# Fused AdaLN, attention and LoRA-MoE kernel: ordering on the vector engine between the last weight splits and the first convolution sums

A Trainium2 kernel in raw Bass, reviewed for correctness before it was run.

## The reference

~~~python
import numpy as np
import jax
import jax.numpy as jnp
def _softmax(x, axis=-1):
    return jax.nn.softmax(x, axis=axis)
def _gelu(x):
    return jax.nn.gelu(x, approximate=True)
def _silu(x):
    return jax.nn.silu(x)
def _sigmoid(x):
    return jax.nn.sigmoid(x)
def _layernorm(x, axis=-1, eps=1e-05):
    m = jnp.mean(x, axis=axis, keepdims=True)
    v = jnp.var(x, axis=axis, keepdims=True)
    return (x - m) / jnp.sqrt(v + eps)
def _scatter_add(tgt, idx, src, axis=0):
    return tgt.at[idx].add(src)
def _segment_sum(src, seg, n):
    return jax.ops.segment_sum(src, seg, n)
kernel_name = 'mk_adaln_attn_ffn_d1_seqx_r4_1d57a6'
def setup_inputs(seed: int=0):
    np.random.seed(seed)
    _w = jnp.asarray
    def _rec_inputs():
        import jax
        import jax.numpy as jnp
        _rk = jax.random.key(seed)
        x = -0.000125 + 0.9999 * jax.random.normal(jax.random.fold_in(_rk, 1), (32, 64, 1024), jnp.float32)
        _lenS = 64 - jax.random.randint(jax.random.fold_in(_rk, 7), (32,), 0, max(1, 64 // 4) + 1, jnp.int32)
        _lenS2 = 64 - jax.random.randint(jax.random.fold_in(_rk, 8), (32,), 0, max(1, 64 // 4) + 1, jnp.int32)
        cond_128 = 0.0061147 + 1.02565 * jax.random.normal(jax.random.fold_in(_rk, 11), (32, 128), jnp.float32)
        fside_S_0 = -0.022604 + 0.987366 * jax.random.normal(jax.random.fold_in(_rk, 12), (64,), jnp.float32)
        return (x, cond_128, fside_S_0)
    x, cond_128, fside_S_0 = _rec_inputs()
    def _L0_cond_setup():
        import jax, jax.numpy as jnp
        import numpy as np
        K = 8
        T = 1.0
        D_EMBD = 128
        IN_C = 64
        OUT_C = 64
        BS = 32
        H = 1024
        HID = 128
        key = jax.random.key(seed)
        ks = jax.random.split(key, 10)
        s = lambda fan_in: 1.0 / np.sqrt(fan_in)
        return {'x': jax.random.normal(ks[0], (BS, IN_C, H), dtype=jnp.float32), 'embedding': jax.random.normal(ks[1], (BS, D_EMBD), dtype=jnp.float32), 'W0': jax.random.normal(ks[2], (D_EMBD, HID), dtype=jnp.float32) * s(D_EMBD), 'b0': jnp.zeros((HID,), dtype=jnp.float32), 'W1': jax.random.normal(ks[3], (HID, HID), dtype=jnp.float32) * s(HID), 'b1': jnp.zeros((HID,), dtype=jnp.float32), 'W2': jax.random.normal(ks[4], (HID, K), dtype=jnp.float32) * s(HID), 'b2': jnp.zeros((K,), dtype=jnp.float32), 'weight': jax.random.normal(ks[5], (K, OUT_C, IN_C, 1), dtype=jnp.float32) * s(IN_C), 'bias_k': jax.random.normal(ks[6], (K, OUT_C), dtype=jnp.float32) * 0.1}
    _L0_cond_all = _L0_cond_setup()
    _L0_cond_in = {k: v for k, v in _L0_cond_all.items() if k in ('W0', 'b0', 'W1', 'b1', 'W2', 'b2', 'weight', 'bias_k')}
    del _L0_cond_all
    def _L0_attn_setup():
        import math
        import jax, jax.numpy as jnp
        import numpy as np
        NUM_HEADS = 32
        HIDDEN = 1024
        HEAD_DIM = HIDDEN // NUM_HEADS
        NEG_INF = -1e+30
        def _alibi_slopes(n: int) -> jnp.ndarray:
            cp2 = 2 ** math.floor(math.log2(n))
            base = 2.0 ** (-2.0 ** (-(math.log2(cp2) - 3)))
            slopes = base ** np.arange(1, cp2 + 1, dtype=np.float64)
            if cp2 != n:
                extra_base = 2.0 ** (-2.0 ** (-(math.log2(2 * cp2) - 3)))
                rem = min(cp2, n - cp2)
                extra = extra_base ** np.arange(1, 1 + 2 * rem, 2, dtype=np.float64)
                slopes = np.concatenate([slopes, extra])
            return jnp.asarray(slopes, dtype=jnp.float32)
        key = jax.random.key(seed)
        k1, k2, k3 = jax.random.split(key, 3)
        B, S = (2, 512)
        hidden_states = jax.random.normal(k1, (B, S, HIDDEN), dtype=jnp.float32)
        Wqkv = jax.random.normal(k2, (HIDDEN, NUM_HEADS * HEAD_DIM + 2 * HEAD_DIM), dtype=jnp.float32) * 0.02
        Wo = jax.random.normal(k3, (HIDDEN, HIDDEN), dtype=jnp.float32) * 0.02
        return {'hidden_states': hidden_states, 'Wqkv': Wqkv, 'Wo': Wo}
    _L0_attn_all = _L0_attn_setup()
    _L0_attn_in = {k: v for k, v in _L0_attn_all.items() if k in ('Wqkv', 'Wo')}
    del _L0_attn_all
    def _L0_cond2_setup():
        import jax, jax.numpy as jnp
        import numpy as np
        from jax import lax
        N, C_IN, L = (32, 64, 1024)
        C_OUT, K, GROUPS = (64, 9, 4)
        C_DIM, PAD, STRIDE = (128, 4, 1)
        key = jax.random.key(seed)
        k1, k2, k3, k4, k5 = jax.random.split(key, 5)
        x = jax.random.normal(k1, (N, C_IN, L), dtype=jnp.float32)
        c = jax.random.normal(k2, (N, C_DIM), dtype=jnp.float32)
        weight = jax.random.normal(k3, (C_OUT, C_IN // GROUPS, K), dtype=jnp.float32)
        c_weight = jax.random.normal(k4, (C_OUT, C_DIM), dtype=jnp.float32)
        bias = jax.random.normal(k5, (C_OUT,), dtype=jnp.float32)
        return {'x': x, 'c': c, 'weight': weight, 'c_weight': c_weight, 'bias': bias}
    _L0_cond2_all = _L0_cond2_setup()
    _L0_cond2_in = {k: v for k, v in _L0_cond2_all.items() if k in ('weight', 'c_weight')}
    del _L0_cond2_all
    def _L0_ffn_setup():
        import jax, jax.numpy as jnp
        import numpy as np
        B, S, IN, OUT = (4, 512, 1024, 1024)
        E, K, R = (8, 2, 16)
        CAP_FACTOR = 3.0
        ALPHA = 1.0 / R
        LN_EPS = 1e-05
        key = jax.random.key(seed)
        ks = jax.random.split(key, 6)
        return {'x': jax.random.normal(ks[0], (B, S, IN), dtype=jnp.float32), 'weight': jax.random.normal(ks[1], (OUT, IN), dtype=jnp.float32) * 0.02, 'lora_A': jax.random.normal(ks[2], (E, IN, R), dtype=jnp.float32) / np.sqrt(R), 'lora_B': jax.random.normal(ks[3], (E, R, OUT), dtype=jnp.float32) * 0.02, 'gw1': jax.random.normal(ks[4], (4 * E, IN), dtype=jnp.float32) * 0.02, 'gb1': jnp.zeros((4 * E,), dtype=jnp.float32), 'ln_gamma': jnp.ones((4 * E,), dtype=jnp.float32), 'ln_beta': jnp.zeros((4 * E,), dtype=jnp.float32), 'gw2': jax.random.normal(ks[5], (E, 4 * E), dtype=jnp.float32) * 0.02, 'gb2': jnp.zeros((E,), dtype=jnp.float32)}
    _L0_ffn_all = _L0_ffn_setup()
    _L0_ffn_in = {k: v for k, v in _L0_ffn_all.items() if k in ('weight', 'lora_A', 'lora_B', 'gw1', 'gb1', 'ln_gamma', 'ln_beta', 'gw2', 'gb2')}
    del _L0_ffn_all
    return {'x': x, 'cond_128': cond_128, 'fside_S_0': fside_S_0, 'L0_cond_W0': _L0_cond_in['W0'], 'L0_cond_b0': _L0_cond_in['b0'], 'L0_cond_W1': _L0_cond_in['W1'], 'L0_cond_b1': _L0_cond_in['b1'], 'L0_cond_W2': _L0_cond_in['W2'], 'L0_cond_b2': _L0_cond_in['b2'], 'L0_cond_weight': _L0_cond_in['weight'], 'L0_cond_bias_k': _L0_cond_in['bias_k'], 'L0_attn_Wqkv': _L0_attn_in['Wqkv'], 'L0_attn_Wo': _L0_attn_in['Wo'], 'L0_cond2_weight': _L0_cond2_in['weight'], 'L0_cond2_c_weight': _L0_cond2_in['c_weight'], 'L0_ffn_weight': _L0_ffn_in['weight'], 'L0_ffn_lora_A': _L0_ffn_in['lora_A'], 'L0_ffn_lora_B': _L0_ffn_in['lora_B'], 'L0_ffn_gw1': _L0_ffn_in['gw1'], 'L0_ffn_gb1': _L0_ffn_in['gb1'], 'L0_ffn_ln_gamma': _L0_ffn_in['ln_gamma'], 'L0_ffn_ln_beta': _L0_ffn_in['ln_beta'], 'L0_ffn_gw2': _L0_ffn_in['gw2'], 'L0_ffn_gb2': _L0_ffn_in['gb2']}
def reference(x, cond_128, fside_S_0, L0_cond_W0, L0_cond_b0, L0_cond_W1, L0_cond_b1, L0_cond_W2, L0_cond_b2, L0_cond_weight, L0_cond_bias_k, L0_attn_Wqkv, L0_attn_Wo, L0_cond2_weight, L0_cond2_c_weight, L0_ffn_weight, L0_ffn_lora_A, L0_ffn_lora_B, L0_ffn_gw1, L0_ffn_gb1, L0_ffn_ln_gamma, L0_ffn_ln_beta, L0_ffn_gw2, L0_ffn_gb2):
    import jax
    import jax.numpy as jnp
    def _L0_cond_ref(x, embedding, W0, b0, W1, b1, W2, b2, weight, bias_k):
        import jax, jax.numpy as jnp
        import numpy as np
        K = 8
        T = 1.0
        D_EMBD = 128
        IN_C = 64
        OUT_C = 64
        BS = 32
        H = 1024
        HID = 128
        h = jax.nn.gelu(embedding @ W0 + b0, approximate=False)
        h = jax.nn.gelu(h @ W1 + b1, approximate=False)
        att = jax.nn.softmax((h @ W2 + b2) / T, axis=-1)
        agg_w = jnp.einsum('bk,koi->boi', att, weight[..., 0])
        agg_b = att @ bias_k
        out = jnp.einsum('boi,bih->boh', agg_w, x) + agg_b[:, :, None]
        return out
    def _L0_attn_ref(hidden_states, Wqkv, Wo):
        import math
        import jax, jax.numpy as jnp
        import numpy as np
        NUM_HEADS = 32
        HIDDEN = 1024
        HEAD_DIM = HIDDEN // NUM_HEADS
        NEG_INF = -1e+30
        def _alibi_slopes(n: int) -> jnp.ndarray:
            cp2 = 2 ** math.floor(math.log2(n))
            base = 2.0 ** (-2.0 ** (-(math.log2(cp2) - 3)))
            slopes = base ** np.arange(1, cp2 + 1, dtype=np.float64)
            if cp2 != n:
                extra_base = 2.0 ** (-2.0 ** (-(math.log2(2 * cp2) - 3)))
                rem = min(cp2, n - cp2)
                extra = extra_base ** np.arange(1, 1 + 2 * rem, 2, dtype=np.float64)
                slopes = np.concatenate([slopes, extra])
            return jnp.asarray(slopes, dtype=jnp.float32)
        B, S, H = hidden_states.shape
        nH, d = (NUM_HEADS, HEAD_DIM)
        scale = d ** (-0.5)
        qkv = hidden_states @ Wqkv
        q = qkv[..., :nH * d].reshape(B, S, nH, d)
        k = qkv[..., nH * d:nH * d + d]
        v = qkv[..., nH * d + d:]
        scores = jnp.einsum('bqhd,bkd->bhqk', q, k) * scale
        pos_q = jnp.arange(S)[:, None]
        pos_k = jnp.arange(S)[None, :]
        slopes = _alibi_slopes(nH)
        alibi = slopes[:, None, None] * (pos_k - pos_q).astype(jnp.float32)
        causal = pos_k <= pos_q
        scores = jnp.where(causal[None, None], scores + alibi[None], NEG_INF)
        probs = jax.nn.softmax(scores, axis=-1)
        attn = jnp.einsum('bhqk,bkd->bqhd', probs, v).reshape(B, S, H)
        return attn @ Wo
    def _L0_cond2_ref(x, c, weight, c_weight, bias):
        import jax, jax.numpy as jnp
        import numpy as np
        from jax import lax
        N, C_IN, L = (32, 64, 1024)
        C_OUT, K, GROUPS = (64, 9, 4)
        C_DIM, PAD, STRIDE = (128, 4, 1)
        out = lax.conv_general_dilated(x, weight, window_strides=(STRIDE,), padding=[(PAD, PAD)], dimension_numbers=('NCH', 'OIH', 'NCH'), feature_group_count=GROUPS)
        ctx = jnp.einsum('nd,od->no', c, c_weight)
        out = out + ctx[:, :, None] + bias[None, :, None]
        return out
    def _L0_ffn_ref(x, weight, lora_A, lora_B, gw1, gb1, ln_gamma, ln_beta, gw2, gb2):
        import jax, jax.numpy as jnp
        import numpy as np
        B, S, IN, OUT = (4, 512, 1024, 1024)
        E, K, R = (8, 2, 16)
        CAP_FACTOR = 3.0
        ALPHA = 1.0 / R
        LN_EPS = 1e-05
        orig_shape = x.shape
        xf = x.reshape(-1, orig_shape[-1])
        N = xf.shape[0]
        capacity = int(CAP_FACTOR * N / E)
        h = xf @ gw1.T + gb1
        mu = jnp.mean(h, axis=-1, keepdims=True)
        var = jnp.mean((h - mu) ** 2, axis=-1, keepdims=True)
        h = (h - mu) * jax.lax.rsqrt(var + LN_EPS) * ln_gamma + ln_beta
        h = jax.nn.relu(h)
        gates = h @ gw2.T + gb2
        top_v, top_i = jax.lax.top_k(gates, K)
        top_g = jax.nn.softmax(top_v, axis=-1)
        onehot = (top_i[..., None] == jnp.arange(E)).astype(xf.dtype)
        counts = onehot.sum(axis=0)
        allowed = (counts <= capacity).astype(xf.dtype)
        w = jnp.einsum('nke,nk,ke->ne', onehot, top_g, allowed)
        main = xf @ weight.T
        tmp = jnp.einsum('ni,eir->enr', xf, lora_A)
        tmp = tmp * w.T[:, :, None]
        lora = jnp.einsum('enr,ero->no', tmp, lora_B) * ALPHA
        out = main + lora
        return out.reshape(*orig_shape[:-1], weight.shape[0])
    x = x + _L0_attn_ref(_L0_cond_ref(x, cond_128, L0_cond_W0, L0_cond_b0, L0_cond_W1, L0_cond_b1, L0_cond_W2, L0_cond_b2, L0_cond_weight, L0_cond_bias_k), L0_attn_Wqkv, L0_attn_Wo)
    x = x + _L0_ffn_ref(_L0_cond2_ref(x, cond_128, L0_cond2_weight, L0_cond2_c_weight, fside_S_0), L0_ffn_weight, L0_ffn_lora_A, L0_ffn_lora_B, L0_ffn_gw1, L0_ffn_gb1, L0_ffn_ln_gamma, L0_ffn_ln_beta, L0_ffn_gw2, L0_ffn_gb2)
    return x
_drawn_inputs = setup_inputs
def setup_inputs(seed=0):
    import zlib
    import numpy as np
    out = dict(_drawn_inputs(seed))
    spreads = {'L0_cond_b0': (0.0, 0.8),
     'L0_cond_b1': (0.0, 2.0),
     'L0_cond_b2': (0.0, 2.0),
     'L0_ffn_gb1': (0.0, 2.0),
     'L0_ffn_ln_gamma': (1.0, 0.6),
     'L0_ffn_ln_beta': (0.0, 0.575),
     'L0_ffn_gb2': (0.0, 0.314)}
    factors = {'L0_cond_W0': 4.787,
     'L0_cond_W1': 4.411,
     'L0_cond_W2': 4.19,
     'L0_cond_bias_k': 7.667,
     'L0_ffn_gw2': 2.68}
    for name, (base, spread) in spreads.items():
        noise = np.random.default_rng([zlib.crc32(name.encode()), seed]).standard_normal(out[name].shape)
        drawn = base * np.exp(spread * noise) if base else spread * noise
        out[name] = jnp.asarray(drawn.astype(out[name].dtype))
    for name, factor in factors.items():
        out[name] = (out[name] * factor).astype(out[name].dtype)
    return out
~~~

## The kernel before

This version failed with a data race:

~~~text
RaceCondition: Single-core race (core 0)
WRITE(cv) without proper synchronization with prior op READ(spare) which is DVE instruction #481, but this WRITE is only synchronized with DVE instructions through #475.
Prior Instruction I-2419 : DVE TensorTensor wait:S[w_hi_done]>=23 out=[dt.float32r@wd_lo_set+6144:[[8192, 128], [1, 1024]]] in=[dt.float32@spare_set:[[1024, 128], [1, 1024]], dt.float32@wd_hi_set+6144:[[8192, 128], [1, 1024]]] op=AluOpType.subtract  update:S[w_lo_done]++1
Current Instruction I-2424 : DVE TensorTensor wait:S[ld_ctx0]>=16 out=[dt.float32@cv_set:[[2048, 128], [128, 8], [1, 64]]] in=[dt.float32@bank6_set:[[512, 128], [16, 8], [128, 4], [1, 16]], dt.float32@ctxb_set:[[256, 128], [0, 8], [1, 64]]] op=AluOpType.add 
~~~

Parts that the change does not touch are left out, as marked.

~~~python
from contextlib import ExitStack
import numpy as np
import concourse.bass as bass
from concourse import mybir
F32 = mybir.dt.float32
F32R = mybir.dt.float32r
ALU = mybir.AluOpType
ACT = mybir.ActivationFunctionType
AX = mybir.AxisListType
P = 128
BS, CH, L = 32, 64, 1024
PAIRS = BS // 2
KC = L // P
NH, HD = 32, 32
QKV = NH * HD + 2 * HD
EX = 8
R = 16
GH = 4 * EX
LG = EX * R + GH
TAPS, PH = 9, 8
LP = L // PH
GROUPS = 4
GC = CH // GROUPS
Y_CUT = 416
N_TOK = BS * CH
CAPACITY = int(3.0 * N_TOK / EX)
XC = PH * (LP + 1)
HALF = 1024
NEG = -1e30
COND1 = BS + 2 * (P + 1)
COND2 = 2 * EX + 4 * CH
COND_ATT = 4
COND_ROWS = 8
COND_AGG = 5
GP = 4
GATE_PARTS = (7, 15, 27, 32)
# ... lines 37 to 39 left out
def build(nc, xt, xp, cond1_d, cond2_d, c_w, wq, wkv, wo, tab, ident_d,
          conv_w, ffn_w, lg_w, lora_b, gate_c, out):
    agg_d = nc.dram_tensor("agg_d", (BS, CH, CH), F32, kind="Internal").ap()
    aggb_d = nc.dram_tensor("aggb_d", (PAIRS, P), F32, kind="Internal").ap()
    ctxb_d = nc.dram_tensor("ctxb_d", (PAIRS, P), F32, kind="Internal").ap()
    x1_d = nc.dram_tensor("x1_d", (PAIRS, P, XC), F32, kind="Internal").ap()
    ctx = ExitStack()
    with ctx:
        def sb(name, shape, dt=F32, stack=ctx):
            return stack.enter_context(nc.sbuf_tensor(name, shape, dt))
        def sem(name):
            return ctx.enter_context(nc.semaphore(name))
# ... lines 52 to 154 left out
        PLACE = [0, 1, 2, 3, 4, 5, 0, 1] + [6, 0, 1, 10, 11, 6, 0, 1] + [0, 7, 9, 8, 0, 7, 9, 8]
# ... lines 156 to 159 left out
        slot = [ctx.enter_context(nc.psum_tensor(f"slot{i}", [P, HALF], F32)) for i in range(3)]
        bank6 = ctx.enter_context(nc.psum_tensor("bank6", [P, 512], F32))
        bank7 = ctx.enter_context(nc.psum_tensor("bank7", [P, 512], F32))
# ... lines 163 to 168 left out
        agg_copied = sem("agg_copied")
        w_hi_done, w_lo_done, w_sum_done = sem("w_hi_done"), sem("w_lo_done"), sem("w_sum_done")
        wsum_kv, cs_psum, cs_ready = sem("wsum_kv"), sem("cs_psum"), sem("cs_ready")
        wkv_hi_done, wkv_lo_done, kv_ready = sem("wkv_hi_done"), sem("wkv_lo_done"), sem("kv_ready")
# ... lines 173 to 189 left out
        LAST = PAIRS - 1
# ... lines 191 to 197 left out
        def _(sp):
# ... lines 199 to 203 left out
            def stage_in(n, src):
                m = before_in_place(n)
                if m is not None:
                    sp.wait_ge(w_hi_done, m + 1)
                    sp.wait_ge(w_lo_done, m + 1)
                    if m < KC:
                        sp.wait_ge(w_sum_done, m + 1)
# ... lines 211 to 255 left out
            sp.wait_ge(w_hi_done, 2 * KC)
            sp.wait_ge(w_lo_done, 2 * KC)
            residual(0)
            next_x(3)
# ... lines 260 to 290 left out
            sp.wait_ge(w_hi_done, 2 * KC + 5)
            sp.wait_ge(w_lo_done, 2 * KC + 5)
            sp.dma_start(stage[:], lora_b).then_inc(ld_lb, 16)
            sp.wait_ge(conv_psum, 1)
# ... lines 295 to 325 left out
        def _(pe):
# ... lines 327 to 413 left out
            def chunk_split(c):
                pe.wait_ge(w_hi_done, c + 1)
                pe.wait_ge(w_lo_done, c + 1)
            pe.wait_ge(wkv_hi_done, 1)
            pe.wait_ge(wkv_lo_done, 1)
# ... lines 419 to 709 left out
            weigh(1, 1)
            with pool.Fori(1, PAIRS // 2) as i:
                for u in range(2):
                    conv_low(2 * i + u, u)
                    weigh(2 * i + u, u)
        @block.vector
        def _(dve):
            def cond(ins, value):
                ins.then_inc(cond_dve, 1)
                dve.wait_ge(cond_dve, value)
            dve.wait_ge(cond_pe, 3)
            dve.wait_ge(ld_cond2, 16)
            cond(dve.tensor_tensor(att[:], bank7[0:BS, 64:64 + EX], b2_sb, ALU.add), 1)
            cond(dve.tensor_reduce(att_s[:, 0:1], att[:], AX.X, ALU.max, negate=True), 2)
            dve.wait_ge(cond_act, 3)
            cond(dve.reciprocal(att_s[:, 2:3], att_s[:, 1:2]), 3)
            cond(dve.tensor_scalar(att[:], att[:], att_s[:, 2:3], None, ALU.mult), COND_ATT)
            dve.wait_ge(cond_pe, 4)
            cond(dve.tensor_copy(att_t[:], bank7[0:EX, 128:128 + BS]), COND_ATT + 1)
            dve.wait_ge(cond_pe, COND_AGG)
            dve.tensor_copy(rows[:, 0, :], bank7[0:BS, 192:192 + CH]).then_inc(cond_dve, 1)
            dve.tensor_copy(rows[:, 1, :], bank7[0:BS, 320:320 + CH]).then_inc(cond_dve, 1)
            dve.tensor_copy(aggb_c[:], bank7[:, 256:256 + BS]).then_inc(cond_dve, 1)
            def split_lo(n, dst_hi, dst_lo, c):
                dve.wait_ge(w_hi_done, n + 1)
                dve.tensor_tensor(dst_lo[:, c, 0:L], places[PLACE[n]], dst_hi[:, c, 0:L].bitcast(F32), ALU.subtract
                                  ).then_inc(w_lo_done, 1)
            dve.wait_ge(wkv_hi_done, 1)
            dve.tensor_tensor(wq_lo[:, :, L:QKV], wkv_sb[:], wq_hi[:, :, L:QKV].bitcast(F32), ALU.subtract
                              ).then_inc(wkv_lo_done, 1)
            split_lo(0, wq_hi, wq_lo, 0)
            split_lo(1, wq_hi, wq_lo, 1)
            for c in range(2, KC):
                split_lo(c, wq_hi, wq_lo, c)
            dve.tensor_reduce(wsum[:, L:QKV], wkv_sb[:].rearrange("p c n -> p n c"), AX.X, ALU.add).then_inc(wsum_kv, 1)
            dve.wait_ge(wsum_kv, 1)
            dve.tensor_copy(wsumk4[:], wsum[:, L:L + HD].unsqueeze(1).to_broadcast([P, 4, HD])).then_inc(wsum_kv, 1)
            dve.wait_ge(cs_psum, 1)
            dve.tensor_copy(cs_q[:], bank7[:, 128:128 + KC + 1]).then_inc(cs_ready, 1)
            dve.tensor_copy(cs_v[:], bank7[:, 160:160 + HD]).then_inc(cs_ready, 1)
            dve.wait_ge(cs_ready, 2)
            def mixed_q(n):
                dve.wait_ge(qt_psum, n + 1)
                dve.wait_ge(ld_aggb, 16 * (n + 1))
                for j in range(4):
                    q = slice(32 * j, 32 * j + 32)
                    dve.scalar_tensor_tensor(
                        out=bdk[q, :, j, :], in0=aggb[q, :].rearrange("p (b k) -> p b k", b=2),
                        scalar=cs_q[q, KC:KC + 1], in1=bank6[q, 2 * P:3 * P].rearrange("p (b k) -> p b k", b=2),
                        op0=ALU.mult, op1=ALU.add)
                for c in range(KC):
                    m = dve.scalar_tensor_tensor(out=qt[:, c, :], in0=aggb[:], scalar=cs_q[:, c:c + 1],
                                                 in1=slot[2][:, P * c:P * c + P], op0=ALU.mult, op1=ALU.add)
                    if c == KC // 2 - 1:
                        m.then_inc(k_ready, 1)
                m.then_inc(qt_ready, 1)
            def mixed_v(n):
                dve.wait_ge(vv_psum, n + 1)
                dve.tensor_copy(aggb_p[:], aggb_c[:, bass.ds(2 * n, 2)]).then_inc(aggb_picked, 1)
                dve.wait_ge(aggb_picked, n + 1)
                for b in range(2):
                    for r in range(2):
                        q = slice(CH * r, CH * r + CH)
                        last = dve.scalar_tensor_tensor(
                            out=bdv[q, b, HD * r:HD * r + HD], in0=cs_v[q, :], scalar=aggb_p[q, b:b + 1],
                            in1=bank7[q, HD * b:HD * b + HD], op0=ALU.mult, op1=ALU.add)
                last.then_inc(bdv_ready, 1)
            dve.wait_ge(zeroed, 4)
            dve.wait_ge(cond_dve, COND_ROWS)
            dve.wait_ge(ld_late, 16)
            mixed_q(0)
            mixed_v(0)
            def softmax_parts(i):
                for hh in range(2):
                    half = sc[:, 16 * hh:16 * hh + 16, :]
                    dve.wait_ge(score_psum, 2 * i + hh + 1)
                    dve.scalar_tensor_tensor(out=half, in0=slot[hh][:].rearrange("p (h k) -> p h k", h=16),
                                             scalar=HD ** -0.5, in1=tab_sb[:, 16 * hh:16 * hh + 16, :],
                                             op0=ALU.mult, op1=ALU.add).then_inc(score_ready, 1)
                    dve.wait_ge(score_ready, 2 * i + hh + 1)
                    dve.tensor_reduce(mx[:, 16 * hh:16 * hh + 16], half, AX.X, ALU.max).then_inc(max_ready, 1)
                for hh in range(2):
                    half = sc[:, 16 * hh:16 * hh + 16, :]
                    dve.wait_ge(exp_ready, 2 * i + hh + 1)
                    dve.tensor_reduce(sm[:, 16 * hh:16 * hh + 16], half, AX.X, ALU.add).then_inc(sum_ready, 1)
                    dve.wait_ge(sum_ready, 2 * i + hh + 1)
                    dve.reciprocal(rs[:, 16 * hh:16 * hh + 16], sm[:, 16 * hh:16 * hh + 16]).then_inc(rsum_ready, 1)
            def residual(n, s=1):
                dve.wait_ge(wo_psum, n + 1)
                dve.wait_ge(ld_xres, 16 * (n + 1))
                for h in range(2):
                    m = dve.tensor_tensor(in_blocks(xres, h), product(s, h), in_blocks(xres, h), ALU.add)
                m.then_inc(x1_ready, 1)
            def at_low(i):
                dve.wait_ge(at_hi_ready, i + 1)
                split = "p c (b t) -> p b c t"
                dve.tensor_tensor(at_lo[:, :, :].rearrange(split, b=2),
                                  slot[2][:].rearrange("p (b c t) -> p b c t", b=2, c=KC),
                                  at_hi[:, :, :].bitcast(F32).rearrange(split, b=2), ALU.subtract
                                  ).then_inc(at_lo_ready, 1)
            softmax_parts(0)
            for c in range(5):
                split_lo(KC + c, wo_hi, wo_lo, c)
            mixed_q(1)
            at_low(0)
            mixed_v(1)
            softmax_parts(1)
            for c in range(5, KC):
                split_lo(KC + c, wo_hi, wo_lo, c)
            mixed_q(2)
            residual(0)
            at_low(1)
            mixed_v(2)
            with dve.Fori(2, LAST - 1) as i:
                softmax_parts(i)
                mixed_q(i + 1)
                residual(i - 1)
                at_low(i)
                mixed_v(i + 1)
            softmax_parts(LAST - 1)
            mixed_q(LAST)
            for c in range(4):
                split_lo(2 * KC + c, wd_hi, wd_lo, c)
            residual(LAST - 2)
            at_low(LAST - 1)
            mixed_v(LAST)
            softmax_parts(LAST)
            for c in range(4, KC):
                split_lo(2 * KC + c, wd_hi, wd_lo, c)
                if c == 5:
                    residual(LAST - 1, 2)
            def conv_sum(n, u, parts=None):
                dve.wait_ge(conv_psum, n + 1)
                dve.wait_ge(ld_ctx[u], 16 * (n // 2 + 1))
                wait_past(dve, cv_kept, n - 1)
                wait_past(dve, lg_psum, n - 1)
                for k, t in enumerate(parts):
                    w = t.shape[1] // PH
                    m = dve.tensor_tensor(cv[:, u, :, w * k:w * k + w].rearrange("p c (g t) -> p c g t", t=GC),
                                          t.rearrange("p (g c t) -> p c g t", c=PH, t=GC),
                                          ctxb[:, u, w * k:w * k + w].rearrange("p (c g t) -> p c g t", c=1, t=GC)
                                          .to_broadcast([P, KC, w // GC, GC]), ALU.add)
                m.then_inc(cv_ready, 1)
            gb1, gamma, beta = (gc[:, GH * t:GH * t + GH].unsqueeze(1).to_broadcast([P, GP, GH]) for t in range(3))
            at = 3 * GH
            gw2 = gc[:, at:at + EX * GH].rearrange("p (a e h) -> p a e h", a=1, e=EX).to_broadcast([P, GP, EX, GH])
            at += EX * GH
            gb2 = gc[:, at:at + EX].unsqueeze(1).to_broadcast([P, GP, EX])
            rank = gc[:, at + EX:at + 2 * EX].unsqueeze(1).to_broadcast([P, GP, EX])
            mean, var, std, rstd, gap, gap_e, top1, top2 = (g_s[:, t, :] for t in range(8))
            def by(v, n):
                return v.unsqueeze(2).to_broadcast([P, GP, n])
            def gate(g, part):
                steps = [(0, *GATE_PARTS)[part]]
                def step(ins):
                    steps[0] += 1
                    ins.then_inc(gate_dve, 1)
                    dve.wait_ge(gate_dve, GATE_PARTS[3] * g + steps[0])
                tt = dve.tensor_tensor
                if part == 0:
                    dve.wait_ge(lg_ready, GP * g + GP)
                    step(tt(g_h[:], lg_all[:, bass.ds(GP * g, GP), EX * R:LG], gb1, ALU.add))
                    step(dve.tensor_reduce(mean, g_h[:], AX.X, ALU.add))
                    step(dve.tensor_scalar(mean, mean, 1.0 / GH, None, ALU.mult))
                    step(tt(g_h[:], g_h[:], by(mean, GH), ALU.subtract))
                    step(tt(g_sq[:], g_h[:], g_h[:], ALU.mult))
                    step(dve.tensor_reduce(var, g_sq[:], AX.X, ALU.add))
                    step(dve.tensor_scalar(var, var, 1.0 / GH, 1e-5, ALU.mult, ALU.add))
                if part == 1:
                    dve.wait_ge(gate_act, 2 * g + 1)
                    step(dve.reciprocal(rstd, std))
                    step(tt(g_h[:], g_h[:], by(rstd, GH), ALU.mult))
                    step(tt(g_h[:], g_h[:], gamma, ALU.mult))
                    step(tt(g_h[:], g_h[:], beta, ALU.add))
                    step(dve.tensor_scalar(g_h[:], g_h[:], 0.0, None, ALU.max))
                    step(tt(g_prod[:], g_h[:].unsqueeze(2).to_broadcast([P, GP, EX, GH]), gw2, ALU.mult))
                    step(dve.tensor_reduce(gates[:], g_prod[:], AX.X, ALU.add))
                    step(tt(gates[:], gates[:], gb2, ALU.add))
                if part == 2:
                    for k, top in enumerate((top1, top2)):
                        step(dve.tensor_reduce(top, gates[:], AX.X, ALU.max))
                        step(tt(cand[:], gates[:], by(top, EX), ALU.is_equal))
                        step(tt(cand[:], cand[:], rank, ALU.mult))
                        step(dve.tensor_reduce(mean, cand[:], AX.X, ALU.max))
                        step(tt(hot1[:, k, :, :], cand[:], by(mean, EX), ALU.is_equal))
                        if k == 0:
                            step(dve.scalar_tensor_tensor(out=gates[:], in0=hot1[:, 0, :, :], scalar=-3e38, in1=gates[:],
                                                          op0=ALU.mult, op1=ALU.add))
                    step(tt(gap, top2, top1, ALU.subtract))
                if part == 3:
                    dve.wait_ge(gate_act, 2 * g + 2)
                    step(dve.tensor_scalar(mean, gap_e, 1.0, None, ALU.add))
                    step(dve.reciprocal(top1, mean))
                    step(dve.tensor_scalar(top1, top1, 1.0 / R, None, ALU.mult))
                    step(tt(top2, top1, gap_e, ALU.mult))
                    dve.tensor_copy(hot[:, :, bass.ds(GP * g, GP), :], hot1[:])
                    for k, top in enumerate((top1, top2)):
                        last = tt(whot[:, k, bass.ds(GP * g, GP), :], hot1[:, k, :, :], by(top, EX), ALU.mult)
                    step(last)
                assert steps[0] == GATE_PARTS[part], steps
            conv_sum(0, 0, (bank6[:], bank7[:]))
            at_low(LAST)
            conv_sum(1, 1, (slot[0][:],))
            residual(LAST)
            evens, odds = (slot[2][:],), (slot[0][:],)
            for n in range(2, 6):
                conv_sum(n, n % 2, (evens, odds)[n % 2])
                if n == 2:
                    dve.wait_ge(lb_hi_ready, 1)
                    dve.tensor_tensor(lb_lo[:], stage[:], lb_hi[:].bitcast(F32), ALU.subtract).then_inc(lb_lo_ready, 1)
            dve.wait_ge(ld_gc, 16)
            def group(g, last=False):
                for part in range(4):
                    gate(g, part)
                    if not (last and part >= 2):
                        conv_sum(GP * g + GP + 2 + part, part % 2, (evens, odds)[part % 2])
            with dve.Fori(0, PAIRS // GP - 2) as g:
                group(g)
            group(PAIRS // GP - 2, True)
            dve.memset(ones_c[:], 1.0)
            for part in range(4):
                gate(PAIRS // GP - 1, part)
            for k in range(2):
                last = dve.tensor_reduce(cnt[:, k, :], hot[:, k, :, :].rearrange("p n e -> p e n"), AX.X, ALU.add)
            last.then_inc(cnt_hot, 1)
            dve.wait_ge(cnt_psum, 1)
            dve.tensor_scalar(allow[:], bank6[:, 256:256 + 2 * EX].rearrange("p (k e) -> p k e", k=2),
                              float(CAPACITY), None, ALU.is_le).then_inc(routed, 1)
            dve.wait_ge(routed, 1)
            dve.tensor_tensor(whot[:], whot[:], allow[:].unsqueeze(2).to_broadcast([P, 2, PAIRS, EX]), ALU.mult
                              ).then_inc(routed, 1)
            dve.wait_ge(routed, 2)
            dve.tensor_tensor(wmix[:], whot[:, 0, :, :], whot[:, 1, :, :], ALU.add).then_inc(wmix_ready, 1)
            def turned_low(n, u):
                dve.wait_ge(tt_hi_ready, n + 1)
                dve.tensor_tensor(tt_lo[:, u, :], (bank6, bank7)[u][:, 0:P], tt_hi[:, u, :].bitcast(F32), ALU.subtract
                                  ).then_inc(tt_lo_ready, 1)
            def out_sum(i, u, s):
                dve.wait_ge(lora_psum, 2 * i + u + 1)
                dve.wait_ge(ld_x1r[u], 16 * (i + 1))
                for h in range(2):
                    t = in_blocks(x1r[:, u, :, :], h)
                    m = dve.tensor_tensor(t, product(s, h), t, ALU.add)
                m.then_inc(out_ready, 1)
            turned_low(0, 0)
            turned_low(1, 1)
            out_sum(0, 0, 2)
            out_sum(0, 1, 1)
            with dve.Fori(1, PAIRS // 2) as i:
                for u in range(2):
                    turned_low(2 * i + u, u)
                    out_sum(i, u, u)
def _phased(a):
    return a.reshape(*a.shape[:-1], LP, PH).swapaxes(-1, -2).reshape(a.shape)
def _blocked(a):
    p = _phased(a)
    return np.roll(p.reshape(*a.shape[:-1], PH, LP), PH // 2, -2).reshape(a.shape)
def _layout(i):
    x = np.asarray(i["x"], np.float32)
    rows = x.reshape(PAIRS, P, L)
    a = {}
    a["xt"] = rows.reshape(PAIRS, P, KC, P).transpose(0, 3, 2, 1)
    xp = np.zeros((PAIRS, P, PH, LP + 1), np.float32)
    blocked = _blocked(rows).reshape(PAIRS, P, PH, LP)
    xp[:, :, :PH // 2, 1:], xp[:, :, PH // 2:, :LP] = blocked[:, :, :PH // 2], blocked[:, :, PH // 2:]
    a["xp"] = xp.reshape(PAIRS, P, XC)
    emb_t = i["cond_128"].T
    a["cond1_d"] = np.concatenate([emb_t, i["L0_cond_W0"], i["L0_cond_b0"].reshape(P, 1),
                                   i["L0_cond_W1"], i["L0_cond_b1"].reshape(P, 1)], 1)
    rest = (i["L0_cond_W2"], np.tile(i["L0_cond_b2"], (BS, 1)), i["L0_cond_bias_k"], i["L0_cond_bias_k"],
            i["L0_cond2_c_weight"].T, i["fside_S_0"].reshape(1, CH))
    a["cond2_d"] = np.concatenate([np.pad(m, ((0, P - m.shape[0]), (0, 0))) for m in rest], 1)
    a["c_w"] = i["L0_cond_weight"][..., 0].transpose(0, 2, 1).reshape(EX, CH * CH)
    wqkv = i["L0_attn_Wqkv"].reshape(KC, P, QKV)
    a["wq"] = wqkv[:, :, :L]
    a["wkv"] = wqkv[:, :, L:].transpose(1, 0, 2)
    a["wo"] = _blocked(i["L0_attn_Wo"]).reshape(KC, P, L)
    slopes = ((2.0 ** -0.25) ** np.arange(1, NH + 1, dtype=np.float64)).astype(np.float32)
    q, k = np.arange(CH)[:, None, None], np.arange(CH)[None, None, :]
    tab = np.where(k <= q, slopes[None, :, None] * (k - q).astype(np.float32), np.float32(NEG))
    a["tab"] = np.concatenate([tab, tab]).astype(np.float32)
    a["ident_d"] = np.eye(P, dtype=np.float32)
    w = i["L0_cond2_weight"]
    cw = np.zeros((GC, PH, GROUPS, 2, PH, GC), np.float32)
    for s in range(2):
        for qi in range(PH):
            for po in range(PH):
                t = PH * s + qi - po
                if 0 <= t < TAPS:
                    for g in range(GROUPS):
                        cw[:, qi, g, s, po, :] = w[GC * g:GC * g + GC, :, t].T
    a["conv_w"] = cw.reshape(P, GROUPS, 2, P)
    def in_rows(m):
        return m.reshape(LP, PH, -1)
    a["ffn_w"] = in_rows(_blocked(i["L0_ffn_weight"].T)).transpose(1, 0, 2)
    lora_a = i["L0_ffn_lora_A"].transpose(1, 0, 2).reshape(L, EX * R)
    a["lg_w"] = in_rows(np.concatenate([lora_a, i["L0_ffn_gw1"].T], 1))
    a["lora_b"] = _blocked(i["L0_ffn_lora_B"].reshape(EX * R, L))
    a["gate_c"] = np.tile(np.concatenate([i["L0_ffn_gb1"], i["L0_ffn_ln_gamma"], i["L0_ffn_ln_beta"],
                                          i["L0_ffn_gw2"].reshape(-1), i["L0_ffn_gb2"],
                                          np.arange(EX, 0, -1).astype(np.float32)]), (P, 1))
    return {k: np.ascontiguousarray(v) for k, v in a.items()}
def kernel(**inputs):
    import concourse.bacc as _bacc
    from concourse.bass_utils import run_bass_kernel_spmd as _run
    host = _layout({k: np.asarray(v) for k, v in inputs.items()})
    nc = _bacc.Bacc("TRN2", target_bir_lowering=False, num_devices=1)
    arrays, args = {}, {}
    for name, a in host.items():
        arrays[f"in_{name}"] = a
        args[name] = nc.dram_tensor(f"in_{name}", a.shape, mybir.dt.from_np(a.dtype), kind="ExternalInput").ap()
    out = nc.dram_tensor("out_0", (PAIRS, P, XC), F32, kind="ExternalOutput").ap()
    build(nc, out=out, **args)
    r = _run(nc, [arrays], core_ids=[0]).results[0]["out_0"]
    r = r.reshape(BS * CH, PH, LP + 1).swapaxes(1, 2).reshape(BS * CH, XC)
    return np.ascontiguousarray(r[:, PH // 2:PH // 2 + L]).reshape(BS, CH, L)
~~~

## The change

The vector engine writes the low halves of the three large weight matrices chunk by chunk, using borrowed buffers as staging for the last matrix. It then adds the context to the convolution result in `cv`, which shares memory with one of those staging buffers, `spare`. The change makes the vector engine wait until all `3 * KC` low-half subtractions have completed before the first convolution sum. The later sums, the gate and the output stage stay as they were.

~~~diff
--- before.py
+++ after.py
@@ -906,8 +906,9 @@
                     for k, top in enumerate((top1, top2)):
                         last = tt(whot[:, k, bass.ds(GP * g, GP), :], hot1[:, k, :, :], by(top, EX), ALU.mult)
                     step(last)
                 assert steps[0] == GATE_PARTS[part], steps
+            dve.wait_ge(w_lo_done, 3 * KC)
             conv_sum(0, 0, (bank6[:], bank7[:]))
             at_low(LAST)
             conv_sum(1, 1, (slot[0][:],))
             residual(LAST)
~~~

## The check

The check is the build for the chip, then a run in the instruction-level simulator with its race detector on. The run must end, and the outputs must be finite and agree with the reference within bounds. The ways it can end:

A. it passes
B. a data race: two accesses to the same memory (SBUF, PSUM or DRAM) that nothing orders, a PSUM bank conflict among them
C. a semaphore race: a wait that different increments can meet, or an increment or clear that is not ordered with a wait and can change what the wait sees
D. deadlock or hang: instructions wait on each other for ever, whether the build finds the cycle, the simulator stops, or the run times out
E. NaN or inf turns up in an output or on the way
F. wrong values: finite, but they differ from the reference by more than the check allows
G. a read of memory that was never written or still holds another tile's data, or an access out of bounds
H. the build refuses the kernel: no space, an operand or instruction that the hardware rules do not allow, or a check of the builder such as low-precision accumulation
I. the chip stops the program with an error

## The review, before the run

**The reported pair.** The earlier access reads `spare_set`, writes `wd_lo` at offset 6144 and waits for `w_hi_done>=23`. That is `split_lo(22, ...)`, chunk 6 of the third matrix, with `PLACE[22]` equal to 9. The later access is the first instruction of `conv_sum(0, 0, (bank6[:], bank7[:]))`. The waits before it, the one on `conv_psum` included, carried vector-engine progress only to #475, so #481 was still open. Issue order alone does not close this. The Trainium skill's VectorE page says consecutive vector instructions do not order their data without a semaphore.

**Count of the new wait.** `KC = L // P = 8`, so the threshold is 24. `w_lo_done` is raised in the shown vector code only by `split_lo`, once per call.
- First matrix: n = 0, 1, then 2..7, giving 8.
- Second matrix: c = 0..4 after `softmax_parts(0)` and 5..7 after `softmax_parts(1)`, giving 16.
- Third matrix: c = 0..3 after `mixed_q(LAST)` and 4..7 after `softmax_parts(LAST)`, giving 24.

No call lies inside a `Fori`. The value 24 is reached exactly when n = 23 completes, and no partial set of increments can meet it.

**What it covers.** The detector states progress as a prefix ("through #475"). The wait on n = 23 therefore covers n = 22, both `residual(LAST - 1, 2)` instructions and everything earlier on this engine. If the second half of `cv` overlies place 7 or 8, `conv_sum(1, 1, ...)` is covered too, since it comes later in program order.

**Other readers of the staging places.** The engine that writes the high halves raises `w_hi_done`. `split_lo(23)` waits for 24 of it, so those reads are ordered before `cv` is written. The loads into `spare` precede the high split through the same chain.

**Deadlock.** All 24 increments come from earlier instructions of the same queue, so the wait adds no cross-engine edge. The old run had already issued past them.

**Stage reuse.** `lora_b` goes into `stage` after both semaphores reach `2 * KC + 5 = 21`. If place 0 is `stage`, its last use is n = 20, so the count fits.

**Later `cv` reuse.** `conv_sum(n)` uses half `n % 2` and calls `wait_past` on `cv_kept` and `lg_psum` with n-1. The PE can reach `lg_psum` only after `cv_ready`, so the chain also orders the engine's own earlier write.

**Loop trips.** Explicit sums are 0..5. `group(0)` and `group(1)` give 6..13, and `group(2, True)` gives 14 and 15, for 16 in all. Gate steps are 7, 8, 12 and 5, matching `GATE_PARTS` 7, 15, 27, 32. Each `step` waits on its own count, and the unstepped `hot` copy is followed by a stepped instruction.

**PSUM.** `conv_sum(0)` reads bank6 and bank7 after `conv_psum`. `at_low(LAST)` reads slot 2 after `at_hi_ready`, and `residual(LAST)` reads slot 1 after `wo_psum`. The change does not move these.

**Numerics.** No arithmetic changes. Ties are broken by `rank` running from 8 down to 1, which picks the lowest index as `top_k` does. The `-3e38` mask stays finite. The weights `1/R/(1+e)` and `e` times that match the softmax with `ALPHA`.

**Least trusted.** The overlay map and the SP, PE and Pool code are left out. The old run stopped at the first `cv` write, so everything after it is unproven here. The SP queue also waits on `sp.wait_ge(conv_psum, 1)`, the same signal that proved too weak. A later load into memory under place 7 or 8 with only that wait would be a second race. Against this, `sp` also holds `w_lo_done>=21`, and a load that ran early would probably have been reported before `cv`.

Chances: A 0.68, B 0.19, C 0.02, D 0.03, E 0.01, F 0.04, G 0.01, H 0.01, I 0.01.
Forecast: A

## The result

The version passed the check.

## Why

**The reported pair.** The earlier access is a vector subtraction that waits `w_hi_done>=23` and writes `wd_lo_set+6144`. In `split_lo`, the wait value is n + 1, so n = 22. The offset 6144 is 6 × 1024, so it is chunk 6 of the third matrix, read through `PLACE[22]`, which is 9. The later access is the first write of `conv_sum(0, 0, (bank6[:], bank7[:]))` into `cv`, which the message treats as the same memory as `spare`.

Both run on the vector engine, in this order in the code. The detector did not accept issue order as synchronization. The waits in front of the old `cv` write carried progress only "through #475", and the read is #481.

**Why the new line closes it.** `dve.wait_ge(w_lo_done, 3 * KC)` asks for 24. `split_lo` raises `w_lo_done` once per call, and the vector code makes 24 calls:
- 2 + 6 for the first matrix
- 5 + 3 for the second
- 4 + 4 for the third

No call is inside a `Fori`. Provided no left-out code raises the semaphore, a count of 24 needs every one of those increments, the one of n = 22 included. The wait stands before all the `conv_sum` calls, so both writes of n = 0 and all later writes to `cv` come after it. Two runs that differ by this line alone decide it: a race without it, a pass with it.

**Why it cannot block.** All 24 increments come from instructions earlier in the same queue. The old run had already issued past them, since it reached the `cv` write.

**Slips that would have broken it (not run).**
- A value of 25 would never be reached, and the engine would stop there.
- A value of 22 would leave the subtraction of n = 22 open, because that is the 23rd increment.
- Waiting on `w_hi_done` for 24 would add nothing: `split_lo(23)` already waits for that. It reports the high halves, not the end of this engine's own read.
- Placing the line after `conv_sum(0, 0, ...)` would leave the reported write as it was.

**`stage`.** The load of `lora_b` follows `sp.wait_ge(w_lo_done, 2 * KC + 5)`, which is 21. The third matrix uses place 0 at n = 16 and n = 20, and 21 increments cover n = 20. The pass shows no race there, whatever place 0 is.

**Later `cv` writes.** Each `conv_sum(n, ...)` calls `wait_past` on `cv_kept` and `lg_psum` with n - 1. The sums are 0 to 5, then 6 to 13 from two loop trips, then 14 and 15: sixteen for sixteen pairs.

**Gate chain.** The steps per part are 7, 8, 12 and 5, which match `GATE_PARTS = (7, 15, 27, 32)`. Each step waits for its own count, `GATE_PARTS[3] * g + steps[0]`.

**Numbers.** The change adds a wait and no arithmetic, so the values rest on the unchanged code. The check found them within bounds.

**Not settled.** The overlay map is left out, so apart from place 9 (`spare`), which the message shows under the first half, which places lie under each half of `cv` is unknown. The pass does not show whether 23 would have been enough, since n = 23 reads place 8 and its relation to `cv` is not visible. The PE, SP and Pool orderings that are left out are vouched for only by the pass.

## On a chip

No chip run is shown. The Trainium skill's VectorE page gives a semaphore as a cure for same-engine read-after-write, but the pair here is a read followed by a write, so whether the old order would have gone wrong on silicon is open. The ScalarE page reports a measured `exp` error of up to 165 ULP; nothing shown says whether the simulator reproduces that, or whether it could move a close top-2 choice.

## The review in hindsight

The forecast was right. The deciding step was the count: "The value 24 is reached exactly when n = 23 completes, and no partial set of increments can meet it." Together with the position of the line before every `conv_sum`, that closes the reported pair and excludes a block.

One sentence claims too much. "The Trainium skill's VectorE page says consecutive vector instructions do not order their data without a semaphore" goes beyond the page, which measured reads after writes. The reported pair is a write after a read. The tool message alone was enough to show that the detector wants a wait for it.

At least two statements were given as facts although their code is left out: that "The PE can reach `lg_psum` only after `cv_ready`", and that `residual(LAST)` reads slot 1, which depends on `product`. The pass is consistent with both but the printed lines do not prove them.

The second race held at 0.19 did not occur. The review was fair to name the left-out overlay map as the least trusted place, because the old run had stopped at the first `cv` write.

## What to carry to other kernels

When one buffer is laid over another, list the last readers of the old contents, those on the writing engine included: the race detector here did not take issue order on one engine as synchronization. Here a wait on the semaphore that the reader itself raises closed the reported pair. Count every increment up to that point, check that the total reaches the threshold and that it needs the reader's own increment, and place the wait before the first write. A semaphore that the producer of the reader's input raises when that input is ready says nothing about the end of the read.
